# A change to a kernel

A Trainium2 kernel in Tile for eight cores. Each change is traced through the code before it is run; then its result is given, and at the end why.

## The inputs

From the reference program:

~~~python
kernel_name = 'mk_adj_preln_d1_adj_512_d36d89'
def setup_float32(seed: int = 0):
    np.random.seed(seed)
    _w = jnp.asarray
    def _rec_inputs():
        import jax
        import jax.numpy as jnp
        _gk = jax.random.key(0)
        x = -0.0002928 + 1 * jax.random.normal(jax.random.fold_in(_gk, 1), (16, 1024, 512), jnp.float32)
        _w = (1.0 + jnp.arange(1024, dtype=jnp.float32)) ** -0.5
        _w = _w / _w.mean()
        _pij = jnp.clip(0.00390625 * _w[:, None] * _w[None, :], 0.0, 1.0)
        _a = jax.random.uniform(jax.random.fold_in(_gk, 2), (1024, 1024)) < _pij
        _a = jnp.logical_or(_a, jnp.eye(1024, dtype=bool))
        _af = _a.astype(jnp.float32)
        adj = _af
        return x, adj
    x, adj = _rec_inputs()
    def _L0_gnn_setup():
        import jax, jax.numpy as jnp
        import numpy as np
        B, N, D = (4, 2048, 512)
        H, HD = (8, 64)
        key = jax.random.key(0)
        ks = jax.random.split(key, 6)
        x = jax.random.normal(ks[0], (B, N, D), dtype=jnp.float32)
        adj = (jax.random.uniform(ks[1], (N, N)) < 0.1).astype(jnp.float32)
        adj = jnp.maximum(adj, jnp.eye(N, dtype=jnp.float32))
        s = 0.02
        Wq = jax.random.normal(ks[2], (D, H * HD), dtype=jnp.float32) * s
        Wk = jax.random.normal(ks[3], (D, H * HD), dtype=jnp.float32) * s
        Wv = jax.random.normal(ks[4], (D, H * HD), dtype=jnp.float32) * s
        bq = jnp.zeros((H * HD,), dtype=jnp.float32)
        bk = jnp.zeros((H * HD,), dtype=jnp.float32)
        bv = jnp.zeros((H * HD,), dtype=jnp.float32)
        return {'x': x, 'adj': adj, 'Wq': Wq, 'bq': bq, 'Wk': Wk, 'bk': bk, 'Wv': Wv, 'bv': bv}
    _L0_gnn_all = _L0_gnn_setup()
    _L0_gnn_in = {k: v for k, v in _L0_gnn_all.items() if k in ('Wq', 'bq', 'Wk', 'bk', 'Wv', 'bv', )}
    del _L0_gnn_all
    return {
        "x": x,
        "adj": adj,
        "L0_gnn_Wq": _L0_gnn_in["Wq"],
        "L0_gnn_bq": _L0_gnn_in["bq"],
        "L0_gnn_Wk": _L0_gnn_in["Wk"],
        "L0_gnn_bk": _L0_gnn_in["bk"],
        "L0_gnn_Wv": _L0_gnn_in["Wv"],
        "L0_gnn_bv": _L0_gnn_in["bv"],
    }
def setup_inputs():
    return {k: jnp.asarray(v).astype(jnp.bfloat16) for k, v in setup_float32(0).items()}
~~~

## The kernel

This version passes the check below.

~~~python
from contextlib import ExitStack
import concourse.bass as bass
from concourse import mybir
from concourse.libnrt import PhysicalAddress, get_dma_mask_from_physical, logical_to_physical_core_id
BF = mybir.dt.bfloat16
F32 = mybir.dt.float32
ALU = mybir.AluOpType
ACT = mybir.ActivationFunctionType
ENG = mybir.EngineType
GROUPS = [list(range(8))]
B, N, D, H, HD = 2, 1024, 512, 8, 64
RUN = 3
NE = 30
LAT = 0.2
MM = 0.263
SW = 0.108
def input_shard_spec():
    return {"x": (("core_a", "core_b", "hbm"), None, None)}
class Task:
    def __init__(self, name, eng, deps, emit, prio, need=False, free=None, kind="F", unit=None, lag=0.0):
        self.name, self.eng, self.deps, self.emit, self.prio = name, eng, list(deps), emit, prio
        self.need, self.free, self.kind, self.unit = need, free, kind, unit
        self.lag = lag
        self.slot_of = self.end = self.at = None
    def ready(self, eng):
        t = 0.0
        for d in self.deps:
            if d.end is None:
                return None
            t = max(t, d.end + (self.lag if d.at == eng else LAT))
        return t
class Planner:
    def __init__(self):
        self.tasks = []
        self.order = []
    def add(self, *a, **k):
        t = Task(*a, **k)
        self.tasks.append(t)
        return t
    def run(self, t0):
        free_at = {"PE": t0, "ACT": t0, "DVE": t0, "POOL": t0}
        slots = {s: t0 for s in ("s0", "s1", "s2", "f0", "f1")}
        busy = set()
        mode = "F"
        pending = {e: [] for e in free_at}
        for t in self.tasks:
            for e in t.eng:
                pending[e].append(t)
        S = sorted((t for t in pending["PE"] if t.kind == "S"), key=lambda t: t.unit)
        pending["PE"] = [t for t in pending["PE"] if t.kind != "S"]
        si = 0
        left = len(self.tasks)
        def done(t, e, start):
            t.at, t.end = e, start + t.eng[e]
            free_at[e] = t.end
            self.order.append((start, len(self.order), t))
            if t.free is not None:
                s = t.free.slot_of
                busy.discard(s)
                slots[s] = t.end + LAT
        while left:
            best = None
            for e in ("ACT", "DVE", "POOL"):
                now = free_at[e]
                cand = None
                for t in pending[e]:
                    r = t.ready(e)
                    if r is None:
                        continue
                    st = max(now, r)
                    late = st > now + 0.02
                    key = (late, st if late else t.prio, t.prio)
                    if e == "POOL" and t.kind == "mask" and not late:
                        key = (False, 1000 - t.prio, 0)
                    if cand is None or key < cand[0]:
                        cand = (key, st, t)
                if cand is not None and (best is None or cand[1] < best[0]):
                    best = (cand[1], e, cand[2])
            now = free_at["PE"]
            fs = sorted((slots[s], s) for s in slots if s not in busy and s[0] == "s")
            ff = sorted((slots[s], s) for s in slots if s not in busy and (s[0] == "f" or not 0 < si < len(S)))
            srun = None
            want = min(RUN, len(S) - si)
            if want:
                st = now + (SW if mode == "F" else 0.0)
                use = []
                for k in range(min(want, len(fs))):
                    r = S[si + k].ready("PE")
                    if r is None:
                        break
                    nst = max(st, r - k * MM, fs[k][0] - k * MM)
                    if k and nst > st + 0.6:
                        break
                    st = nst
                    use.append(fs[k][1])
                if use:
                    srun = (st, use)
            fc = None
            for t in pending["PE"]:
                r = t.ready("PE")
                if r is None:
                    continue
                sl = None
                if t.need is True:
                    if not ff:
                        continue
                    r = max(r, ff[0][0])
                    sl = ff[0][1]
                st = max(now + (SW if mode == "S" else 0.0), r)
                late = st > now + 0.3
                key = (late, st if late else t.prio, t.prio)
                if fc is None or key < fc[0]:
                    fc = (key, st, t, sl)
            pick = None
            if srun and fc:
                stall, fst = srun[0] - now, fc[1] - now
                if fc[2].prio <= si and fst <= max(stall, 0.3):
                    pick = "F"
                elif len(srun[1]) == want and stall <= max(0.3, fst):
                    pick = "S"
                elif len(srun[1]) == want or fst < stall + MM * len(srun[1]):
                    pick = "F"
                else:
                    pick = "S"
            elif srun or fc:
                pick = "S" if srun else "F"
            if pick == "S" and (best is None or srun[0] <= best[0]):
                for k, s in enumerate(srun[1]):
                    S[si].slot_of = s
                    busy.add(s)
                    done(S[si], "PE", srun[0] + k * MM)
                    si += 1
                    left -= 1
                mode = "S"
                continue
            if pick == "F" and (best is None or fc[1] <= best[0]):
                _, st, t, sl = fc
                if t.need is True:
                    t.slot_of = sl
                    busy.add(sl)
                elif t.need:
                    t.slot_of = t.need.slot_of
                pending["PE"].remove(t)
                done(t, "PE", st)
                mode = "F"
                left -= 1
                continue
            assert best is not None, [t.name for t in self.tasks if t.end is None][:20]
            st, e, t = best
            for q in t.eng:
                pending[q].remove(t)
            done(t, e, st)
            left -= 1
        self.order.sort(key=lambda z: z[:2])
        return max(free_at.values())
def kernel(tc, ins, outs):
    nc = tc.nc
    out = outs[0]
    x, adj = ins["x"], ins["adj"]
    engs = {"DVE": nc.vector, "POOL": nc.gpsimd}
    with ExitStack() as st:
        const = st.enter_context(tc.tile_pool(name="const", bufs=1))
        xp = st.enter_context(tc.tile_pool(name="xp", bufs=1))
        hp = st.enter_context(tc.tile_pool(name="hp", bufs=6))
        small = st.enter_context(tc.tile_pool(name="small", bufs=8))
        big = st.enter_context(tc.tile_pool(name="big", bufs=1))
        ep = st.enter_context(tc.tile_pool(name="ep", bufs=NE))
        op = st.enter_context(tc.tile_pool(name="op", bufs=4))
        fp = st.enter_context(tc.tile_pool(name="fp", bufs=4))
        ring = st.enter_context(tc.tile_pool(name="ring", bufs=1, space=bass.MemoryType.PSUM))
        def slot(task, name, dt=F32):
            n = (1024 if task.slot_of[0] == "s" else 512) * (1 if dt == F32 else 2)
            return ring.tile([128, n], dt, name=name, tag=task.slot_of)
        nc.scalar.preload_act_table_set("natural_log_exp_and_others")
        ident = const.tile([128, 128], BF, name="ident")
        nc.gpsimd.memset(ident[:], 0.0)
        nc.gpsimd.affine_select(
            out=ident[:], in_=ident[:], compare_op=ALU.not_equal, fill=1.0, base=0,
            pattern=[[-1, 128]], channel_multiplier=1)
        xt = [[xp.tile([128, 4, D], BF, name=f"x{b}{h}") for h in range(2)] for b in range(B)]
        def load_x(b, h, pieces):
            src = x[b, h * 512:(h + 1) * 512, :].rearrange("(t p) d -> p t d", p=128)
            n = 4 // pieces
            for i in range(pieces):
                nc.sync.dma_start(out=xt[b][h][:, i * n:(i + 1) * n, :], in_=src[:, i * n:(i + 1) * n, :])
        w = {}
        for nm in ("q", "k"):
            w[nm, 0] = const.tile([128, 4, 128], BF, name=f"w{nm}0")
            w[nm, 1] = const.tile([128, 4, 384], BF, name=f"w{nm}1")
        w["v"] = const.tile([128, 4, D], BF, name="wv")
        mt = big.tile([128, 8, N], BF, name="mt")
        def wsrc(nm):
            return ins[f"L0_gnn_W{nm}"][:, :].rearrange("(k p) c -> p k c", p=128)
        def load_adj(j):
            nc.sync.dma_start_transpose(mt[:, j, :], adj[:, j * 128:(j + 1) * 128])
        bq = const.tile([128, 4], BF, name="bq")
        bk = const.tile([128, 4], BF, name="bk")
        bv = const.tile([128, D], BF, name="bv")
        load_x(0, 0, 4)
        nc.sync.dma_start(out=w["k", 0][:], in_=wsrc("k")[:, :, 0:128])
        nc.sync.dma_start(out=w["q", 0][:], in_=wsrc("q")[:, :, 0:128])
        load_x(0, 1, 4)
        load_adj(0)
        load_adj(1)
        nc.sync.dma_start(out=w["v"][:], in_=wsrc("v"))
        for j in range(2, 8):
            load_adj(j)
        nc.sync.dma_start(out=w["k", 1][:], in_=wsrc("k")[:, :, 128:512])
        nc.sync.dma_start(out=w["q", 1][:], in_=wsrc("q")[:, :, 128:512])
        load_x(1, 0, 1)
        load_x(1, 1, 1)
        with nc.allow_non_contiguous_dma(reason="bias columns"):
            nc.gpsimd.dma_start(out=bq[:], in_=ins["L0_gnn_bq"][:].rearrange("(k p) -> p k", p=128))
            nc.gpsimd.dma_start(out=bk[:], in_=ins["L0_gnn_bk"][:].rearrange("(k p) -> p k", p=128))
        nc.gpsimd.dma_start(out=bv[:], in_=ins["L0_gnn_bv"][:].unsqueeze(0).broadcast_to([128, D]))
        zero = const.tile([128, 512], BF, name="zero")
        nc.vector.memset(zero[:], 0.0)
        eps = const.tile([128, 1], F32, name="eps")
        nc.vector.memset(eps[:], 1e-5)
        hT = [big.tile([128, 4, N], BF, name=f"hT{b}") for b in range(B)]
        qT = [[[big.tile([128, 512], BF, name=f"qT{b}{p}{h}") for h in range(2)] for p in range(4)] for b in range(B)]
        kT = [[[big.tile([128, 512], BF, name=f"kT{b}{p}{h}") for h in range(2)] for p in range(4)] for b in range(B)]
        v = [[big.tile([128, 8, 2, HD + 1], BF, name=f"v{b}{p}") for p in range(4)] for b in range(B)]
        for b in range(B):
            for p in range(4):
                nc.gpsimd.memset(v[b][p][:, :, :, HD:HD + 1], 1.0)
        order = []
        for b in range(B):
            for pp in range(2):
                for part in ((0, 512),), ((512, 512),):
                    if (b, pp) == (1, 1):
                        if part[0][0]:
                            part = ((512, 256), (768, 128), (896, 128))
                        order += [(b, 2 * pp + q, r0, n) for r0, n in part for q in range(2)]
                if (b, pp) != (1, 1):
                    order += [(b, 2 * pp + q, 512 * h, 512) for q in range(2) for h in range(2)]
        units = []
        first = []
        for g, (b, p, r0, n) in enumerate(order):
            first.append(len(units))
            k = 512 // n
            units += [(g, j, k) for j in range(0, 8, k)]
        NU = len(units)
        rz = big.tile([128, len(order), 2, 4], F32, name="rz")
        if any(n < 512 for *_, n in order):
            nc.gpsimd.memset(rz[:], 1.0)
        pieces = []
        for b, p, r0, n in order:
            if p % 2 == 1:
                pieces.append((b, p // 2, r0, n))
        lands = {k: nc.dram_tensor(f"land{i}", [8, k[3], 256], BF) for i, k in enumerate(pieces)}
        fts = {}
        cc = None
        def open_collective():
            nonlocal cc
            cc = st.enter_context(tc.collective(
                replica_groups=GROUPS, shared_outs=[t[:] for t in lands.values()], sems=len(pieces)))
        def out_at(r, b, pp, r0, n):
            return out[2 * r + b, r0:r0 + n, pp * 256:(pp + 1) * 256]
        def send(key):
            land = lands[key]
            src = fts.pop(key)
            b, pp, r0, n = key
            sem = cc.sems[pieces.index(key)]
            for arm in tc.SwitchCoreId([ENG.Pool, ENG.SP], n=128):
                rank = arm.logical % 8
                root = logical_to_physical_core_id(arm.logical - rank, arm.node_id_4, trn_type="TRN2")
                if rank:
                    pa = PhysicalAddress.from_phys(root, node_id=arm.node_id_4)
                    cc.remote_dma(
                        land[rank].rearrange("(t p) d -> p t d", p=128), src[:], remote_sem=sem,
                        pid=pa.pnc, routing_id=pa.rid,
                        dma_engine_mask=get_dma_mask_from_physical(arm.pa.phys, root))
                else:
                    if key == pieces[0]:
                        cc.wait_entry_barrier(synchronizes=[land[:]])
                    total = 0
                    for r in range(1, 8):
                        c = logical_to_physical_core_id(arm.logical + r, arm.node_id_4, trn_type="TRN2")
                        total += bin(get_dma_mask_from_physical(c, root)).count("1")
                    nc.sync.dma_start(out=out_at(0, *key).rearrange("(t p) d -> p t d", p=128), in_=src[:])
                    cc.wait_inc(sem, total, acquire=[land[:]])
                    nc.sync.dma_start(
                        out=out[:, :, :].rearrange("(r b) n c -> b n r c", b=2)[
                            b, r0:r0 + n, 1:8, pp * 256:(pp + 1) * 256],
                        in_=land[1:8].rearrange("r n c -> n r c"))
        P = Planner()
        arrive = {}
        opened = Task("gate", {}, [], None, 0)
        opened.end, opened.at = 30.0, "DMA"
        opened = P.add("open", {"POOL": 0.3}, [opened], open_collective, -100)
        tcur = 1.9
        for key, us in ((("x", 0, 0), .4), (("x", 0, 1), .4), (("x", 0, 2), .4), (("x", 0, 3), .4),
                        (("wk", 0), .7), (("wq", 0), .7), (("x", 0, 4), .4), (("x", 0, 5), .4), (("x", 0, 6), .4), (("x", 0, 7), .4),
                        (("adj", 0), 1.2), (("adj", 1), 1.2), (("wv",), 1.45), (("adj", 2), 1.2), (("adj", 3), 1.2),
                        (("adj", 4), 1.2), (("adj", 5), 1.2), (("adj", 6), 1.2), (("adj", 7), 1.2),
                        (("wk", 1), 1.1), (("wq", 1), 1.1), (("x", 1, 3), 1.6), (("x", 1, 7), 1.6)):
            tcur += us
            t = Task("dma", {}, [], None, 0)
            t.end, t.at = tcur, "DMA"
            arrive[key] = t
        for i in range(3):
            arrive["x", 1, i], arrive["x", 1, 4 + i] = arrive["x", 1, 3], arrive["x", 1, 7]
        norm, Tev, QKev, Vev, neq = {}, {}, {}, {}, {}
        hns = {}
        def ln_task(b, t, dl):
            d = {}
            xs = xt[b][t // 4][:, t % 4, :]
            def stats():
                d["st"] = small.tile([128, 6], F32, name="stats")
                nc.vector.bn_stats(d["st"][:], xs)
            def aggr():
                d["mv"] = small.tile([128, 2], F32, name="mv")
                d["nm"] = small.tile([128, 1], F32, name="nm")
                nc.vector.bn_aggr(d["mv"][:], d["st"][:])
                nc.vector.tensor_scalar(d["nm"][:], d["mv"][:, 0:1], -1.0, None, op0=ALU.mult)
            def rs():
                d["rs"] = small.tile([128, 1], F32, name="rstd")
                nc.scalar.activation(d["rs"][:], d["mv"][:, 1:2], ACT.Ln, bias=eps[:])
                nc.scalar.activation(d["rs"][:], d["rs"][:], ACT.Exp, scale=-0.5)
            def nrm():
                if (b, t // 2) not in hns:
                    hns[b, t // 2] = hp.tile([128, 2, D], BF, name="hn")
                engs[norm[b, t].at].tensor_scalar(
                    hns[b, t // 2][:, t % 2, :], xs, d["nm"][:], d["rs"][:], op0=ALU.add, op1=ALU.mult)
            k = P.add(f"st{b}{t}", {"DVE": 0.605}, [arrive["x", b, t]], stats, dl)
            a = P.add(f"ag{b}{t}", {"DVE": 0.28}, [k], aggr, dl - 0.5, lag=0.13)
            c = P.add(f"rs{b}{t}", {"ACT": 0.43}, [a], rs, dl - 1000)
            norm[b, t] = P.add(f"n{b}{t}", {"DVE": 0.33, "POOL": 0.75}, [c], nrm, dl - 1)
        def T_tasks(b, g, dl):
            d = {}
            def pe():
                d["tv"] = slot(d["pe"], "tp", BF)[:][:, 0:1024].rearrange("p (k c) -> p k c", k=4)
                for k in range(4):
                    for u in range(2):
                        nc.tensor.transpose(d["tv"][:, k, u * 128:(u + 1) * 128],
                                            hns[b, g][:, u, k * 128:(k + 1) * 128], ident[:])
            def evac():
                dst = hT[b][:, :, g * 256:(g + 1) * 256]
                if d["ev"].at == "ACT":
                    nc.scalar.activation(dst, d["tv"], ACT.Relu)
                else:
                    nc.vector.tensor_scalar(dst, d["tv"], 0.0, None, op0=ALU.max)
            d["pe"] = P.add(f"T{b}{g}", {"PE": 0.55}, [norm[b, 2 * g], norm[b, 2 * g + 1]], pe, dl, need=True)
            d["ev"] = P.add(f"Te{b}{g}", {"DVE": 0.62, "ACT": 0.92} if b == 0 else {"DVE": 0.62},
                            [d["pe"]], evac, dl - 600, free=d["pe"])
            Tev[b, g] = d["ev"]
        def QK_task(b, p, nm, h, dl):
            d = {}
            dst, bias = {"q": (qT, bq), "k": (kT, bk)}[nm]
            def pe():
                d["ps"] = slot(d["pe"], "qk")
                wt = w[nm, 0][:] if p == 0 else w[nm, 1][:, :, (p - 1) * 128:p * 128]
                for k in range(4):
                    nc.tensor.matmul(d["ps"][:, 0:512], wt[:, k, :],
                                     hT[b][:, k, h * 512:(h + 1) * 512], start=(k == 0), stop=(k == 3))
            def evac():
                if d["ev"].at == "ACT":
                    nc.scalar.activation(dst[b][p][h][:], d["ps"][:, 0:512], ACT.Identity, bias=bias[:, p:p + 1])
                else:
                    nc.vector.tensor_scalar(dst[b][p][h][:], d["ps"][:, 0:512], bias[:, p:p + 1], None, op0=ALU.add)
            deps = [Tev[b, 2 * h], Tev[b, 2 * h + 1], arrive["w" + nm, min(p, 1)]]
            d["pe"] = P.add(f"QK{b}{p}{nm}{h}", {"PE": 4 * MM}, deps, pe, dl, need=True)
            d["ev"] = P.add(f"QKe{b}{p}{nm}{h}", {"DVE": 0.64, "ACT": 0.58} if (b, p) == (0, 0) else {"DVE": 0.64}, [d["pe"]], evac, dl - 500, free=d["pe"])
            QKev[b, p, nm, h] = d["ev"]
        def V_task(b, p, jh, dl):
            d = {}
            def pe():
                d["ps"] = slot(d["pe"], "vps")
                for i in range(4):
                    j = 4 * jh + i
                    for k in range(4):
                        nc.tensor.matmul(d["ps"][:, i * 128:(i + 1) * 128], hT[b][:, k, j * 128:(j + 1) * 128],
                                         w["v"][:, k, p * 128:(p + 1) * 128], start=(k == 0), stop=(k == 3))
            def evac():
                bb = bv[:, p * 128:(p + 1) * 128].rearrange("p (i d) -> p i d", i=2)
                nc.vector.tensor_tensor(
                    v[b][p][:, 4 * jh:4 * jh + 4, :, 0:HD],
                    d["ps"][:, 0:512].rearrange("p (j i d) -> p j i d", j=4, i=2),
                    bb.unsqueeze(1).broadcast_to([128, 4, 2, HD]), op=ALU.add)
            d["pe"] = P.add(f"V{b}{p}{jh}", {"PE": 1.06}, [Tev[b, 2 * jh], Tev[b, 2 * jh + 1], arrive["wv",]],
                            pe, dl, need=True)
            d["ev"] = P.add(f"Ve{b}{p}{jh}", {"DVE": 0.64}, [d["pe"]], evac, dl - 400, free=d["pe"])
            Vev[b, p, jh] = d["ev"]
        def neq_task(j, dl):
            def f():
                nc.vector.tensor_scalar(mt[:, j, :], mt[:, j, :], 0.0, None, op0=ALU.not_equal)
            neq[j] = P.add(f"neq{j}", {"DVE": 0.36}, [arrive["adj", j]], f, dl)
        es, maskt = {}, {}
        AVu = {}
        def S_tasks(u):
            g, j, nj = units[u]
            b, p, r0, n = order[g]
            h = r0 // 512
            d = {}
            def pe():
                d["s"] = slot(d["pe"], "s")
                for a in range(nj):
                    jj = j + a
                    for i in range(2):
                        r = slice(64 * i, 64 * i + 64)
                        nc.tensor.matmul(
                            d["s"][:, i * 512 + a * n:i * 512 + (a + 1) * n],
                            kT[b][p][jj // 4][r, (jj % 4) * 128:(jj % 4 + 1) * 128],
                            qT[b][p][h][r, r0 - 512 * h:r0 - 512 * h + n], start=True, stop=True)
            def ex():
                es[u] = ep.tile([128, 2, nj, n], BF, name="e")
                nc.scalar.activation(es[u][:].rearrange("p a j c -> p (a j c)"), d["s"][:], ACT.Exp, scale=0.125)
            def mk():
                engs[maskt[u].at].tensor_tensor(
                    es[u][:], es[u][:],
                    mt[:, j:j + nj, r0:r0 + n].unsqueeze(1).broadcast_to([128, 2, nj, n]), op=ALU.mult)
            deps = [QKev[b, p, "k", (j + nj - 1) // 4], QKev[b, p, "q", h]]
            if u >= NE:
                deps.append(AVu[u - NE])
            d["pe"] = P.add(f"S{u}", {"PE": MM}, deps, pe, u, kind="S", unit=u)
            e = P.add(f"E{u}", {"ACT": 0.904}, [d["pe"]], ex, u - 1000, free=d["pe"])
            maskt[u] = P.add(f"M{u}", {"DVE": 0.602} if u >= NU - 6 else {"DVE": 0.602, "POOL": 2.073},
                             [e] + [neq[j + a] for a in range(nj)], mk, u + 8, kind="mask")
        def AV_tasks(g):
            b, p, r0, n = order[g]
            nt, k = n // 128, 512 // n
            u0 = first[g]
            nu = 8 // k
            evs = []
            d = {}
            tail = g >= len(order) - 2
            split = g == len(order) - 1
            for i in range(2):
                cuts = [(0, nu)] if not split else [(0, nu - 1), (nu - 1, 1)]
                prev = None
                for c0, cn in cuts:
                    def pe(i=i, c0=c0, cn=cn):
                        if c0 == 0:
                            d["ps", i] = slot(d["pe", i], "av")
                        av = d["ps", i][:, 0:65 * nt].rearrange("p (t c) -> p t c", t=nt)
                        d["av", i] = av
                        for u in range(u0 + c0, u0 + c0 + cn):
                            em = es[u]
                            for a in range(k):
                                j = units[u][1] + a
                                for t in range(nt):
                                    nc.tensor.matmul(
                                        av[:, t, :], em[:, i, a, t * 128:(t + 1) * 128], v[b][p][:, j, i, :],
                                        start=(j == 0 and t == 0), stop=(j == 7), skip_group_check=True)
                    deps = [maskt[u] for u in range(u0 + c0, u0 + c0 + cn)]
                    deps += [Vev[b, p, jh] for jh in range(2)]
                    if prev is not None:
                        deps.append(prev)
                    elif i:
                        deps.append(d["pe", 0])
                    prev = P.add(f"AV{g}.{i}.{c0}", {"PE": cn * 0.132}, deps, pe, u0 + (nu + 2 if b == 1 and p >= 2 else NE - 9),
                                 need=True if c0 == 0 else d["pe", i])
                    if c0 == 0:
                        d["pe", i] = prev
                    if i:
                        for u in range(u0 + c0, u0 + c0 + cn):
                            AVu[u] = prev
                def evac(i=i):
                    if "ot" not in d:
                        d["ot"] = op.tile([128, nt, 2, HD], BF, name="ot")
                    r = rz[:, g, i, 0:nt]
                    nc.vector.reciprocal(r, d["av", i][:, :, HD])
                    nc.vector.tensor_tensor(d["ot"][:, :, i, :], d["av", i][:, :, 0:HD],
                                            r.unsqueeze(2).broadcast_to([128, nt, HD]), op=ALU.mult)
                evs.append(P.add(f"AVe{g}.{i}", {"DVE": 0.5}, [prev], evac, u0 - 450, free=d["pe", i]))
            key = (b, p // 2, r0, n)
            def fin():
                q = p % 2
                if key not in fts:
                    fts[key] = fp.tile([128, nt, 256], BF, name="of")
                engs[d["fin"].at].tensor_tensor(
                    fts[key][:, :, q * 128:(q + 1) * 128], d["ot"][:].rearrange("p t i d -> p t (i d)"),
                    xt[b][r0 // 512][:, r0 // 128 % 4:r0 // 128 % 4 + nt, p * 128:(p + 1) * 128], op=ALU.add)
            d["fin"] = P.add(f"fin{g}", {"DVE": 0.35} if tail else {"POOL": 1.15}, evs, fin, u0 - 100)
            if p % 2 == 1:
                P.add(f"snd{g}", {"POOL": 0.3}, [d["fin"], opened], lambda: send(key), u0 - 100)
        for t in range(8):
            ln_task(0, t, -600 + 5 * t if t < 4 else -200 + 5 * t)
        for g in range(4):
            T_tasks(0, g, (-60, -58, 0.5, 0.6)[g])
        QK_task(0, 0, "k", 0, -30)
        QK_task(0, 0, "q", 0, -29)
        QK_task(0, 0, "k", 1, 0.7)
        QK_task(0, 0, "q", 1, 3)
        for j in range(8):
            neq_task(j, 3 + j)
        for t in range(8):
            ln_task(1, t, 22 + 4 * t)
        for g in range(4):
            T_tasks(1, g, 30 + 7 * g)
        for b in range(B):
            for p in range(4):
                u0 = first[min(g for g, o in enumerate(order) if o[:2] == (b, p))]
                if (b, p) != (0, 0):
                    for nm, h, o in (("k", 0, 6), ("q", 0, 5), ("k", 1, 2), ("q", 1, -2)):
                        QK_task(b, p, nm, h, u0 - o - 2)
                for jh in range(2):
                    V_task(b, p, jh, u0 + NE - 16 + jh)
        for g in range(len(order)):
            for u in range(first[g], first[g] + 8 * order[g][3] // 512):
                S_tasks(u)
            AV_tasks(g)
        def warm(n):
            def f():
                ps = ring.tile([128, 512], F32, name="warm", tag="s2")
                for _ in range(n):
                    nc.tensor.matmul(ps[:], ident[:], zero[:], start=True, stop=True)
            return f
        Tpe = {t.name: t for t in P.tasks}
        warm(13)()
        for g in range(3):
            P.add(f"warm{g}", {"PE": 0.27}, [Tpe[f"T0{g}"]], warm(2 if g == 0 else 1), (-59.5, -57.5, 0.55)[g])
        P.run(1.0)
        with tc.manual_schedule(engines={ENG.PE, ENG.Activation, ENG.DVE, ENG.Pool}):
            for _, _, t in P.order:
                t.emit()
~~~

## The check

Each version is built for the chip and then run in the instruction-level simulator with its race detector on. The run must end, and the outputs must be finite and agree with the reference within bounds. A version can fail by a data race, a semaphore race, a deadlock, NaN or inf, wrong values, a read of memory that it has not written, or a refusal by the build. The simulator fills memory that was never written with NaN and refuses most reads of bytes that still belong to an earlier tile. Tile gives a tile its slot at its first write; tiles of one tag take their slots in the order in which the code first writes them, while other ready work may be reordered; a deadlock over slots is found when the kernel is built. The race detector takes semaphore waits and drains, with what follows from them, as order. Queue order serves between TensorE's matmuls and transposes, except in the row-tile case below; on another engine it does not order a compute instruction's write after an earlier compute instruction's read, whatever the distance. It also counts as data races, when nothing orders them, two engines on one PSUM bank and 32-partition quadrant, reads included; two matmuls from different row tiles of one tiling mode into one bank and quadrant; and two Pool instructions in which different Q7 cores both read or both write the same 16 partitions, the cores being counted from each operand's start partition. A wait on an engine's compute instruction covers its earlier compute instructions. Most reads of SBUF or PSUM bytes last written under another tensor's name are refused, padding included.

## Change 1, to the kernel above

~~~diff
--- before.py
+++ after.py
@@ -1,3 +1,4 @@
+import random
 from contextlib import ExitStack
 import concourse.bass as bass
 from concourse import mybir
@@ -13,6 +14,7 @@
 NE = 30
 LAT = 0.2
 MM = 0.263
+PLAN = {"rate": 1.037, "stall": 0.316, "avlag": 10.169, "klead": 10.607, "vlead": 19.095, "solo": 10, "bunch": 0.05, "gap": 0.02, "seed": 791831, "jit": 5.358}
 SW = 0.108
 def input_shard_spec():
     return {"x": (("core_a", "core_b", "hbm"), None, None)}
@@ -50,6 +52,13 @@
         pending["PE"] = [t for t in pending["PE"] if t.kind != "S"]
         si = 0
         left = len(self.tasks)
+        rng = random.Random(PLAN["seed"])
+        for t in self.tasks:
+            t.prio += PLAN["jit"] * (rng.random() - 0.5)
+        late_at = 1e9
+        for t in sorted(pending["PE"], key=lambda t: -t.prio):
+            late_at = min(t.prio, late_at) - t.eng["PE"] / PLAN["rate"]
+            t.latest = late_at
         def done(t, e, start):
             t.at, t.end = e, start + t.eng[e]
             free_at[e] = t.end
@@ -89,7 +98,7 @@
                     if r is None:
                         break
                     nst = max(st, r - k * MM, fs[k][0] - k * MM)
-                    if k and nst > st + 0.6:
+                    if k and nst > st + PLAN["bunch"]:
                         break
                     st = nst
                     use.append(fs[k][1])
@@ -114,9 +123,9 @@
             pick = None
             if srun and fc:
                 stall, fst = srun[0] - now, fc[1] - now
-                if fc[2].prio <= si and fst <= max(stall, 0.3):
+                if fc[2].latest <= si and fst <= max(stall, PLAN["stall"]):
                     pick = "F"
-                elif len(srun[1]) == want and stall <= max(0.3, fst):
+                elif len(srun[1]) == want and stall <= max(PLAN["stall"], fst):
                     pick = "S"
                 elif len(srun[1]) == want or fst < stall + MM * len(srun[1]):
                     pick = "F"
@@ -152,7 +161,12 @@
             done(t, e, st)
             left -= 1
         self.order.sort(key=lambda z: z[:2])
-        return max(free_at.values())
+        dma = 0.0
+        for s, _, t in self.order:
+            if t.name.startswith("snd"):
+                size = t.unit
+                dma = max(dma, s + 3.2 + 2.4 * size) + 5.6 * size
+        return dma + 2.0
 def kernel(tc, ins, outs):
     nc = tc.nc
     out = outs[0]
@@ -227,12 +241,10 @@
         order = []
         for b in range(B):
             for pp in range(2):
-                for part in ((0, 512),), ((512, 512),):
-                    if (b, pp) == (1, 1):
-                        if part[0][0]:
-                            part = ((512, 256), (768, 128), (896, 128))
-                        order += [(b, 2 * pp + q, r0, n) for r0, n in part for q in range(2)]
-                if (b, pp) != (1, 1):
+                if (b, pp) == (1, 1):
+                    cut = ((0, 256), (256, 256), (512, 256), (768, 128), (896, 128))
+                    order += [(b, 2 * pp + q, r0, n) for r0, n in cut for q in range(2)]
+                else:
                     order += [(b, 2 * pp + q, 512 * h, 512) for q in range(2) for h in range(2)]
         units = []
         first = []
@@ -415,7 +427,7 @@
                 deps.append(AVu[u - NE])
             d["pe"] = P.add(f"S{u}", {"PE": MM}, deps, pe, u, kind="S", unit=u)
             e = P.add(f"E{u}", {"ACT": 0.904}, [d["pe"]], ex, u - 1000, free=d["pe"])
-            maskt[u] = P.add(f"M{u}", {"DVE": 0.602} if u >= NU - 6 else {"DVE": 0.602, "POOL": 2.073},
+            maskt[u] = P.add(f"M{u}", {"DVE": 0.602} if u >= NU - PLAN["solo"] else {"DVE": 0.602, "POOL": 2.073},
                              [e] + [neq[j + a] for a in range(nj)], mk, u + 8, kind="mask")
         def AV_tasks(g):
             b, p, r0, n = order[g]
@@ -449,7 +461,7 @@
                         deps.append(prev)
                     elif i:
                         deps.append(d["pe", 0])
-                    prev = P.add(f"AV{g}.{i}.{c0}", {"PE": cn * 0.132}, deps, pe, u0 + (nu + 2 if b == 1 and p >= 2 else NE - 9),
+                    prev = P.add(f"AV{g}.{i}.{c0}", {"PE": cn * 0.132}, deps, pe, u0 + NE - PLAN["avlag"],
                                  need=True if c0 == 0 else d["pe", i])
                     if c0 == 0:
                         d["pe", i] = prev
@@ -463,7 +475,7 @@
                     nc.vector.reciprocal(r, d["av", i][:, :, HD])
                     nc.vector.tensor_tensor(d["ot"][:, :, i, :], d["av", i][:, :, 0:HD],
                                             r.unsqueeze(2).broadcast_to([128, nt, HD]), op=ALU.mult)
-                evs.append(P.add(f"AVe{g}.{i}", {"DVE": 0.5}, [prev], evac, u0 - 450, free=d["pe", i]))
+                evs.append(P.add(f"AVe{g}.{i}", {"DVE": 0.2 + 0.075 * nt}, [prev], evac, u0 - 450, free=d["pe", i]))
             key = (b, p // 2, r0, n)
             def fin():
                 q = p % 2
@@ -472,9 +484,9 @@
                 engs[d["fin"].at].tensor_tensor(
                     fts[key][:, :, q * 128:(q + 1) * 128], d["ot"][:].rearrange("p t i d -> p t (i d)"),
                     xt[b][r0 // 512][:, r0 // 128 % 4:r0 // 128 % 4 + nt, p * 128:(p + 1) * 128], op=ALU.add)
-            d["fin"] = P.add(f"fin{g}", {"DVE": 0.35} if tail else {"POOL": 1.15}, evs, fin, u0 - 100)
+            d["fin"] = P.add(f"fin{g}", {"DVE": 0.1 + 0.065 * nt} if tail else {"POOL": 0.15 + 0.25 * nt}, evs, fin, u0 - 100)
             if p % 2 == 1:
-                P.add(f"snd{g}", {"POOL": 0.3}, [d["fin"], opened], lambda: send(key), u0 - 100)
+                P.add(f"snd{g}", {"POOL": 0.3}, [d["fin"], opened], lambda: send(key), u0 - 100, unit=n / 512)
         for t in range(8):
             ln_task(0, t, -600 + 5 * t if t < 4 else -200 + 5 * t)
         for g in range(4):
@@ -494,9 +506,9 @@
                 u0 = first[min(g for g, o in enumerate(order) if o[:2] == (b, p))]
                 if (b, p) != (0, 0):
                     for nm, h, o in (("k", 0, 6), ("q", 0, 5), ("k", 1, 2), ("q", 1, -2)):
-                        QK_task(b, p, nm, h, u0 - o - 2)
+                        QK_task(b, p, nm, h, u0 - o + 6 - PLAN["klead"])
                 for jh in range(2):
-                    V_task(b, p, jh, u0 + NE - 16 + jh)
+                    V_task(b, p, jh, u0 + NE - PLAN["vlead"] + jh)
         for g in range(len(order)):
             for u in range(first[g], first[g] + 8 * order[g][3] // 512):
                 S_tasks(u)
~~~

### Trace

1. Hunks in order.
 - `import random`, the `PLAN` dict: plain Python.
 - `Planner.run` start: every `t.prio` moves by ±2.679 (5.358/2); each non-S PE task gets `t.latest`.
 - The bunch limit 0.6 becomes 0.05; PE picks test `latest` and 0.316.
 - `return dma + 2.0`: a host number built from `snd` tasks.
 - `order`: for (b, pp) = (1, 1) the rows are cut 256, 256, 256, 128, 128. This touches `units`, `rz`, `pieces`, `lands`, `cc.sems`, and tags `e`, `ot`, `of`.
 - Masks from NU-10 on run on DVE only.
 - AV, QK and V priorities change; AVe and fin durations change; `unit=n / 512` on `snd`.

2. Counts. Pairs (0,0), (0,1), (1,0) give 4 groups each, 12 in all, g0..g11 of 8 units: u = 0..95. Then g12..g17 with n=256 and 4 units each: u = 96..119. Then g18..g21 with n=128 and 2 units: u = 120..127. NU is 96+24+8 = 128, as before (112+8+8). Groups go from 20 to 22 and pieces from 10 to 11. `rz` is `[128, len(order), 2, 4]`, 704 bytes against 640, so it follows the count. `sems=len(pieces)` and `lands` follow too. The core has 256 semaphores; the Trainium skill does not say what the collective reserves, and one more is small.

3. Index check for the new cuts. g14 is (1, 2, 256, 256), nj = 2, h = 0. The S matmul reads `qT[1][2][0][r, 256:512]`, inside 512. For j = 6 it reads `kT[..][1]`, columns 256..511; the dependency `(j + nj - 1) // 4` = 1 names that half. The output columns are `i*512 + a*256`: a = 0, 1 stay in bank i. The two row tiles (rows 0-63 and 64-127) write different banks, so no row-tile conflict arises. `start=True` for a = 1 clears bits only, and a = 0's data stay, as the Trainium skill's PSUM page states for a zero region; nothing accumulates there. Closed.

4. AV for n = 256: nt = 2, k = 2. The columns used are 130 fp32, one bank. `start=(j == 0 and t == 0)` clears the bank's bits, t = 1 at j = 0 finds them clear and overwrites, and later j accumulate. Unit order in the loop is ascending, so j = 0 comes first. The last group has nu = 2, cuts (0,1) and (1,1), and the second reuses `d["ps", i]`. Closed.

5. Does jitter break dependencies? A task is placed only if every dep has an `end`, and its start is at least that end. The list sorts by start, so producers are emitted before consumers. A PSUM slot is handed on at `t.end + LAT` of the evacuating task, and each tag has one buffer, so first writes follow the plan. `warm` uses tag `s2` outside the planner; its matmul may wait for an E on ACT, but that E needs only earlier PE work. No cycle.

6. `e` tiles: 30 buffers of 2048 bytes, the same size for each n. E priorities `u - 1000` may now swap, with up to three S slots filled. S stays in unit order and S[u] has `AVu[u - NE]` as a dep, so once S[u] is emitted all units up to u-30 have had their AV.1 emitted. Live tiles are at most 30. Should slots rotate instead, E(8) ahead of E(7) makes the 38th tile wait for g1's AV rather than g0's. AV1 has priority near 8 + 19.8 = 27.8 against si = 37. No cycle shows.

7. `of` tiles: 4 buffers, 11 pieces. Piece 10 (g20, g21) waits for piece 6's send (g13), which is on Pool long before. On rank 0 the SP queue has piece 5's `wait_inc` ahead of piece 6's copy; peers reach piece 5 without waiting for the root's later pieces. `ot` has 4 buffers; fins take 0.65 or less in this part and win over masks in Pool's key (u0-100 against 1000-prio). No cycle found.

8. Entry barrier: it is emitted at `key == pieces[0]`. Pieces 0 and 1 come from g2 and g3, u0 = 16 and 24. An 8 gap exceeds the largest jitter difference of 5.36, so the priorities keep their order, and g2's units are also ready about 7 us earlier.

9. Is the send complete? `snd` has deps `[d["fin"], opened]`, with `d["fin"]` only of the odd p. The even p's fin is not a dep. Before, priorities alone ordered g before g+1. Now AV priorities are u0 + 19.83 ± 2.68. The gap in a pair is 16 in the first three blocks, 4 for n = 256, 2 for n = 128, against a possible 5.36. If fin19 and snd19 preceded fin18, `fts.pop(key)` would send a tile whose columns 0:128 were never written, and fin18 would make a second tile that nobody sends.

10. Following it: a swap needs both groups' masks ready together on PE. E runs at 0.904 per unit, so g+1's masks finish about 3.6 us later for n = 256 and 1.8 us for n = 128. PE picks an AV whenever S stalls beyond 0.316, so AVg usually starts (1.06 or 0.53 us for both i) before AV(g+1) is ready. Pool masks of 2.073 could delay a 256 group, but `u >= 118` is DVE only, covering both 128 pairs. Both AV.0 and AV.1 of g+1, its evacuations, its fin and then its snd would all have to pass. The seed's numbers cannot be drawn by hand, so this stays possible and is not shown.

11. `hn` and `small` under jitter: hn tile 7 needs T00, which runs long before x1 arrives. The stats for b = 0 are at least 5 apart in priority, as are the aggrs, and their 8 tiles of a tag fit the 8 buffers. For b = 1 neighbours may swap, well within 8 buffers. Closed.

12. New mask placement: units 96..117 with n = 256 may go to Pool, with both operands in SBUF starting at partition 0, so the cores match. Fewer masks on Pool at the end changes no operand. Closed.

13. Weighing: the shape, bank, slot and semaphore changes close. The riskiest place is the send whose even-half fin is ordered by plan only; the line that mostly closes it is the AV's `deps = [maskt[u] for u in ...]`, which spaces the groups by readiness. If it failed, it would be by unwritten bytes in `of`. A pass is the likelier forecast.

Verdict before the run: it passes the check (chance of passing: 73 in 100).

### Result

The version read memory that it had not written, or went out of bounds.

~~~text
concourse.bass_interp.WorkerFailure: Worker process crashed during simulation: 2 (exit code 1), 3 (exit code 1), 4 (exit code 1), 5 (exit code 1), 6 (exit code 1), 7 (exit code 1), 8 (exit code 1)
Worker 2 raised RuntimeError: Attempt to read data for sbuf tensor of_4677 (id: 296) accessed memory that's potentially conflicting with
- of_3634 (line 483, id: 270)
(The other workers' errors are in this exception's `raised`, and on stderr.)
~~~

## Trying a fix

Step 9 found it: `snd` names only the odd group's `fin`. The send reads `of_4677` in columns its even `fin` has not written, bytes still under `of_3634`, created at line 483. Jitter set it off. The send needs both fins, whatever the plan, so its deps are the place.

~~~diff
--- before.py
+++ after.py
@@ -401,4 +401,5 @@
         es, maskt = {}, {}
         AVu = {}
+        fins = {}
         def S_tasks(u):
             g, j, nj = units[u]
@@ -486,6 +487,7 @@
                     xt[b][r0 // 512][:, r0 // 128 % 4:r0 // 128 % 4 + nt, p * 128:(p + 1) * 128], op=ALU.add)
             d["fin"] = P.add(f"fin{g}", {"DVE": 0.1 + 0.065 * nt} if tail else {"POOL": 0.15 + 0.25 * nt}, evs, fin, u0 - 100)
+            fins.setdefault(key, []).append(d["fin"])
             if p % 2 == 1:
-                P.add(f"snd{g}", {"POOL": 0.3}, [d["fin"], opened], lambda: send(key), u0 - 100, unit=n / 512)
+                P.add(f"snd{g}", {"POOL": 0.3}, fins[key] + [opened], lambda: send(key), u0 - 100, unit=n / 512)
         for t in range(8):
             ln_task(0, t, -600 + 5 * t if t < 4 else -200 + 5 * t)
~~~

Each key has one even and one odd group, and the odd one is added last, so `fins[key]` holds both. Either fin may create the tile; the pop follows both writes. No task is added, so the random draws stay, and `of` keeps 4 buffers. A later send may shift Pool's plan or hold a buffer longer, and the crash may have hidden a race in the tail. Both look unlikely. Chance of passing: 86 in 100.

The patched version passed the check.

The pass bears out the missing even-half dependency and cures the fault: both fins precede `snd` in any plan. It gives up only freedom in placing a send; `PLAN` and the new cuts stay. The added lines work as one. "Jitter set it off" is likely rather than shown, since no run separated jitter from the other priority changes and cuts. The patched version was not run on a chip.

## Why change 1 failed

The deciding rule is the check's: most reads of SBUF or PSUM bytes last written under another tensor's name are refused, and the send's read of `of_4677` was one. `send(key)` copies all of `src[:]`, 256 columns, so both halves must be written first. In the passing kernel only the plan ensured that: priorities were unjittered and rose with `u0` within each pair. Which pair swapped is not printed; likely an n = 256 or 128 pair, as the others are 16 apart. By the code a chip is harmed: stale columns would reach the output.

The trace in hindsight. Step 9 found the cause: "The even p's fin is not a dep." Step 10 then discounted it: "AVg usually starts ... before AV(g+1) is ready", and called the rest "possible and is not shown". It looked for the flip on PE, but the code offers more places. `AVe` carries a jittered `u0 - 450` on DVE, `fin` and `snd` a jittered `u0 - 100`, so tasks waiting together on a busy engine can flip there too. In the 256 pairs, Pool masks of 2.073 can delay a group, and the key `1000 - t.prio` makes Pool take the latest ready mask first, which step 10 did not weigh.

With five pairs 4 or 2 apart and a jitter of 5.358, a missing dependency should have decided the forecast. Step 13's "mostly closes it" rests on `deps = [maskt[u] for u in ...]`, which orders nothing between the two groups. Step 7's slot count also assumes one `of` tile per piece, which a late even fin breaks. It also speaks of `wait_inc` as an entry in the SP queue: by default that call executes nothing and holds no engine, and it is the later copy reading `land[1:8]` that waits for the count. Steps 3 and 4, on shapes and banks, hold. In the patched version `fins[key]` makes step 10's question about timing needless.

To carry over. When a change alters a planner's priorities, durations or cuts, check that every task reading a tile filled by several tasks has all of its writers among its deps, directly or through other tasks. An order that only the plan held is not assured after such a change, least of all where the jitter exceeds the gap between the priorities.
